# A change to a kernel

A Trainium2 kernel in raw Bass. Each change is traced through the code before it is run; then its result is given, and at the end why.

## The inputs

From the reference program:

~~~python
kernel_name = 'mk_gnn_preln_d4_gnn_r8_e872c0'
~~~

The reference program's inputs, by name, type and shape:

~~~text
x: float32 [12500, 64]
src: int32 [400000]
dst: int32 [400000]
edge_attr_32: float32 [400000, 32]
L0_gnn_W1: float32 [128, 64]
L0_gnn_b1: float32 [64]
L0_gnn_W2: float32 [64, 64]
L0_gnn_b2: float32 [64]
L1_gnn_W1_l: float32 [64, 128]
L1_gnn_b1: float32 [128]
L1_gnn_W1_r: float32 [64, 128]
L1_gnn_W2_l: float32 [128, 64]
L1_gnn_b2: float32 [64]
L1_gnn_W2_r: float32 [128, 64]
L2_gnn_W1: float32 [96, 128]
L2_gnn_b1: float32 [128]
L2_gnn_W2: float32 [128, 64]
L2_gnn_b2: float32 [64]
L2_gnn_W3: float32 [128, 128]
L2_gnn_b3: float32 [128]
L2_gnn_W4: float32 [128, 64]
L2_gnn_b4: float32 [64]
~~~

## The kernel

This version passes the check below. Parts that the changes do not touch are left out, as marked.

~~~python
import numpy as np
import concourse.bass as bass
from concourse import mybir
from contextlib import ExitStack
F32 = mybir.dt.float32
BF16 = mybir.dt.bfloat16
I32 = mybir.dt.int32
I16 = mybir.dt.int16
U8 = mybir.dt.uint8
F16 = mybir.dt.float16
ALU = mybir.AluOpType
ACT = mybir.ActivationFunctionType
AX = mybir.AxisListType.X
PART = 128
NODES, D = 12500, 64
# ... lines 16 to 18 left out
BLOCKS = -(-NODES // PART)
# ... lines 20 to 24 left out
ITERS = -(-(TILES + BLOCKS - 1) // UNROLL)
# ... lines 26 to 29 left out
MAP_CHUNKS = MAPPED // PART
STEP_COLS = MAPPED + UNROLL
CLERKS = 125
GRAINS = 16
PARTS_G = 15
CH = 7
CHUNKS = BLOCKS // CH
# ... lines 37 to 57 left out
REAL_CHUNKS = NODES_PAD // GROUP // PART
CODE = 4
NO_CODE = 500
BATCH = 4
# ... lines 62 to 64 left out
PER_CLERK = CHUNKS * PARTS_G
TILE_WORDS = 2 * PART + 1
ADJ_BLOCKS = ITERS * SLOTS * SLOT_G * GROUP // PART
HALF_B = BLOCKS // 2
# ... lines 69 to 81 left out
SPAN_BLOCKS = 2 * SRC_G
STRIPS = 7
FIRST_B = (0, 4 * SPAN_BLOCKS)
COUNT_B = (4 * SPAN_BLOCKS, BLOCKS - 4 * SPAN_BLOCKS)
TAIL_UNITS = BLOCKS - UNITS
TAIL_STATIC = TAIL_UNITS - 6 * STRIPS
DONE_TILE = SLOT * (CYCLE + LAG - 2)
NEAR_EARLY = 46
# ... lines 90 to 95 stand in the diff
    ctx = ExitStack()
    with ctx:
        def sb(name, shape, dt=F32, stack=ctx):
            return stack.enter_context(nc.sbuf_tensor(name, shape, dt))
        def dram(name, shape, dt=F32):
            return nc.dram_tensor(name, shape, dt).ap()
        ctx.enter_context(nc.allow_non_contiguous_dma(reason="a few single words for each partition"))
# ... lines 103 to 108 left out
        def S(name):
            name = FINISHED[name][0] if name in FINISHED else OTHER_BRANCH.get(name, name)
            if name not in sems:
                sems[name] = ctx.enter_context(nc.semaphore(name))
            return sems[name]
        def earlier(name):
            return FINISHED[name][1]
        adjacency = [dram(f"adjacency{k}", (ADJ_BLOCKS, PART, COUNT_B[k] * PART), BF16) for k in range(2)]
# ... lines 117 to 168 left out
        def acc(width):
            return big[:, 0:(BLOCKS + 1) * width].rearrange("p (g f) -> p g f", f=width)
        def split(width, n):
            words = n * 3 * width // 2
            return big[:, ACC_WORDS:ACC_WORDS + words].bitcast(BF16).rearrange("p (g k f) -> p g k f", k=3, f=width)
# ... lines 174 to 177 left out
        ps = ctx.enter_context(nc.psum_tensor("ps", [PART, 8, 512], F32))
# ... lines 179 to 182 left out
        def code_bufs(a):
# ... lines 184 to 186 left out
            return dict(hot=codes[:, 0:GROUP_CHUNKS * PART], low=codes[:, GROUP_CHUNKS * PART:2 * GROUP_CHUNKS * PART],
                        got=got, near_i=a("near_i", [PART, ADJ_BLOCKS + 1], I32), near_cur=a("near_cur", [PART, 1], I32), near_got=a("near_got", [PART, GRAINS], I32), bad=a("bad", [PART, REAL_CHUNKS]), sum=a("bad_sum", [PART, 1]), late=a("late", [PART, 1]), wide=a("wide", [PART, 2]), after=a("after", [PART, HALF_B - 1]),
# ... lines 189 to 195 left out
        def prep_bufs(a):
# ... lines 197 to 200 left out
            return dict(ends=big[:, 0:2 * TILES].bitcast(I32).rearrange("p (k t) -> p k t", k=2), st_idx=a("st_idx", [PART, 2, MAP_CHUNKS], I16),
# ... lines 202 to 204 left out
                        first=a("first", [CLERKS, PER_CLERK], I32), high_i=a("high_i", [CLERKS, PER_CLERK], I32),
# ... lines 206 to 218 left out
        def ring_bufs(a):
            return dict(adj=a("ring", [PART, 2, BLOCKS, PART], BF16))
# ... lines 221 to 232 left out
        PAIR = dict(cat=rows_w[:, 0:2 * PART].rearrange("p (b f) -> p b f", b=2), catT=rows_w[:, 2 * PART:4 * PART],
                    h1T=rows_w[:, 4 * PART:6 * PART], sums=rows_w[:, 6 * PART:6 * PART + 2 * (D + 1)].rearrange("p (b f) -> p b f", b=2),
                    inv=rows_w[:, 7 * PART + 16:7 * PART + 18],
                    spare=rows_w[:, 8 * PART:8 * PART + 2 * CH * D].rearrange("p (b g f) -> p b g f", b=2, f=D), z=squares)
        TURN = dict(hc=rows_w[:, 0:PART].rearrange("p (b f) -> p b f", b=2), hT=rows_w[0:D + 1, PART:3 * PART],
                    rst=rows_w[:, 3 * PART:5 * PART].rearrange("p (b f) -> p b f", b=2),
                    sums=rows_w[:, 5 * PART:6 * PART].rearrange("p (b f) -> p b f", b=2),
# ... lines 240 to 254 left out
        NODE = dict(strip=node_w(0, 2 * strip_words).bitcast(BF16).rearrange("p (b o h j) -> p b o h j", b=2, o=2, j=PART),
# ... lines 256 to 271 left out
        SUM, L1, L2R, RING = (stage(m) for m in (sum_bufs, l1_bufs, l2_pre_bufs, ring_bufs))
# ... lines 273 to 290 left out
        DENSE = {"l1a": 0, "l1b": 1, "l3": 2}
        def node_at(node, c, j):
            if j >= LAG:
                node(c - 1, j - LAG)
            elif j < NODE_STAGES - LAG:
                node(c - 2, j + LAG)
        def cycles(eng, slot, node, unit, spans=((0, LOOPED),)):
# ... lines 298 to 305 left out
            for first, last in spans:
                with eng.Fori(first, last) as g:
                    with eng.Fori(0, SPAN // 2) as i:
                        for j in range(CYCLE):
                            slot(g * SPAN + i + DENSE_FROM, j)
                            unit(g, i, j, 0, first)
                            node_at(node, g * SPAN + i + DENSE_FROM, j)
                    for j in range(CYCLE):
                        slot(g * SPAN + (SPAN // 2 + DENSE_FROM), j)
                        unit(g, SPAN // 2, j, 1, first)
                        node_at(node, g * SPAN + (SPAN // 2 + DENSE_FROM), j)
                    with eng.Fori(SPAN // 2 + 1, SPAN) as i:
                        for j in range(CYCLE):
                            slot(g * SPAN + i + DENSE_FROM, j)
                            unit(g, i, j, 2, first)
# ... lines 321 to 335 left out
        def tail_node(node, t):
            if t < NODE_STAGES - LAG:
                node(HALF_B - 2, t + LAG)
            elif t < 2 * NODE_STAGES - LAG:
                node(HALF_B - 1, t - (NODE_STAGES - LAG))
# ... lines 341 to 347 left out
        def _(sp):
            sp.dma_start(MP["ends"][:, :, :], A["tile_ends"].unsqueeze(0).to_broadcast([PART, 2, TILES])).then_inc(S("ends_spread"), 16)
            sp.dma_start(MP["first"][:, :], A["grains"]).then_inc(S("grains_loaded"), 16)
# ... lines 351 to 393 left out
            for k, word in enumerate((step_rows[0:1, SEAM_TO:SEAM_TO + 1], step_rows[0:1, SEAM_FROM:SEAM_FROM + 1],
# ... lines 395 to 417 left out
            def store_part(b, part):
                if part == 0:
                    sp.wait_ge(S("l0_evac"), b * 16 + 16)
                half, count = part // 2, COUNT_B[part // 2] // 2
                first = part % 2 * count
                sp.dma_start(adjacency[half][bass.ds(b, 1), :, first * PART:(first + count) * PART].rearrange("o p f -> (o p) f"),
                             adj_out[:, bass.ds(b % 2, 1), FIRST_B[half] + first:FIRST_B[half] + first + count, :]
# ... lines 425 to 453 left out
                         .to_broadcast([PART, D])).then_inc(S("carry_loaded"), 16)
            for part in range(4):
                store_part(ADJ_BLOCKS - 1, part)
            sp.wait_ge(S("adj_stored"), 4 * 16 * ADJ_BLOCKS)
            sp.dma_start(x_sb[:, 0:BLOCKS - 1, :],
                         A["x"][0:(BLOCKS - 1) * PART, :].rearrange(blocked, p=PART)).then_inc(S("x_loaded"), 16)
            sp.wait_ge(S("x_zeroed"), 2)
# ... lines 461 to 469 stand in the diff
                for k in range(4):
                    half(0, k, layer != "l1b")
# ... lines 472 to 478 stand in the diff
                _, tiles = nc.values_load_multi_w_load_instructions(
                    tile_row[0:1, bass.ds(i * UNROLL + s * SLOT, SLOT)], engines=[sp.engine], min_val=0, max_val=TILES - 1,
                    skip_runtime_bounds_check_because="tile_row is clamped to TILES - 1 when it is made")
                if not isinstance(i, int) or i:
                    sp.wait_ge(S("l2_pre"), i * SLOTS + (s + 1 - SLOTS))
                for k in range(SLOT):
                    sp.dma_start(L2E["ea"][:, s, k, :], A["edge_attr_T"][bass.ds(tiles[k], 1), :, :]
                                 .rearrange("o f e -> (o f) e")).then_inc(S(f"l2_ea{s}"), 16)
            bad = bad_groups(sp)
            with sp.If(bad == 0):
                sp.dma_start(masks[:, 0, :].bitcast(I32), A["slot_first"].unsqueeze(0).to_broadcast([PART, EVEN_COLS // SLOT])
                             ).then_inc(S("ends_spread"), 16)
                adjacency_blocks("l1a")
                adjacency_blocks("l1b")
# ... lines 493 to 507 left out
                def strip(g, i, j, part, first):
                    n, half = j - 2, int(first * SPAN_BLOCKS >= FIRST_B[1])
                    if 0 <= n < UNITS:
                        w, group, v = unit_of(g, i, n, part)
                        sp.wait_ge(S("l3_unit"), w + 1)
                        load_strip(NODE["strip"][:, n % 2, :, :, :], half, group, v).then_inc(S(f"l3_strip{n % 2}"), 16)
                def load_strip(strip, half, group, v):
                    return sp.dma_start(strip.rearrange("p o h j -> p o (h j)"),
                                        adjacency[half][bass.ds(v * 2, 2), :, bass.ds((group - FIRST_B[half] // SRC_G) * (SRC_G * PART), SRC_G * PART)]
                                        .rearrange("o p f -> p o f"))
                edge = FIRST_B[1] // SPAN_BLOCKS
                cycles(sp, slot, lambda p, j: None, strip, ((0, edge), (edge, LOOPED)))
                sp.wait_ge(S("l2_added"), 2 * EVEN)
                def last_strip(t, k):
# ... lines 522 to 524 left out
                    elif t >= STRIPS - 2:
# ... lines 526 to 556 left out
        def _(pool):
# ... lines 558 to 569 left out
            def gathers0():
                for first, last, near in ((0, NEAR_LOOPED, True), (NEAR_LOOPED, ADJ_BLOCKS, False)):
                    with pool.Fori(first, last) as b:
# ... lines 573 to 583 left out
            def near_early(first, last):
                for b in range(max(first, NEAR_LOOPED), min(last, BLOCKS)):
                    nc.gpsimd.indirect_dma_start(out=GRP["near"][:, b, :], out_offset=None, in_=dst_grains,
                                                 in_offset=bass.IndirectOffsetOnAxis(GRP["near_i"][:, b:b + 1], 0)).then_inc(S("near_got"), 16)
            def gathers(layer, table, width, turn=0):
                ready = turn * (ITERS + 1) * SLOTS
                with pool.Fori(0, ITERS) as i:
                    for s in range(SLOTS):
                        pool.wait_ge(S(f"{layer}_idx"), i * SLOTS + (ready + s + 1))
                        pool.sem_inc(S("pool_begun"), 1)
                        for k in range(SLOT):
                            nc.gpsimd.indirect_dma_start(
                                out=rows[:, s, k, 0:width], out_offset=None, in_=table,
                                in_offset=bass.IndirectOffsetOnAxis(idx[:, s, k:k + 1], 0)).then_inc(S(f"{layer}_rows{s}"), 16)
# ... lines 598 to 637 left out
            with pool.If(bad == 0):
                pool.wait_ge(S("adj_used"), 2 * 2 * BLOCKS)
# ... lines 640 to 656 left out
        def _(act):
            def indices(layer, i, s):
                nc.scalar.copy(idx[:, s, :], src_st[:, bass.ds(i * UNROLL + s * SLOT, SLOT)]).then_inc(S(f"{layer}_idx"), 1)
            def standard_deviation(layer):
                act.wait_ge(S("variance"), NORMS.index(layer) + 1)
# ... lines 662 to 682 left out
            for t in range(MAP_BATCHES):
                act.wait_ge(S("map_turned"), t + 1)
                width = min(BATCH, MAP_CHUNKS - t * BATCH) * PART
                cols = slice(t * BATCH * PART, t * BATCH * PART + width)
                nc.scalar.copy(src_st[:, cols], ps[:, 2 * (t % 2), 0:width])
                nc.scalar.copy(rel_st[:, cols], ps[:, 2 * (t % 2) + 1, 0:width]).then_inc(S("map_done"), 1)
# ... lines 689 to 699 left out
            for t in range(GROUP_BATCHES):
                act.wait_ge(S("group_turned"), t + 1)
                width = min(BATCH, REAL_CHUNKS - t * BATCH) * PART
                cols = slice(t * BATCH * PART, t * BATCH * PART + width)
                nc.scalar.copy(GRP["hot"][:, cols], ps[:, 4 + 2 * (t % 2), 0:width])
                nc.scalar.copy(GRP["low"][:, cols], ps[:, 5 + 2 * (t % 2), 0:width]).then_inc(S("group_done"), 1)
# ... lines 706 to 746 left out
            def sums(layer):
                used = DENSE[layer] * ITERS * SLOTS
                for s in range(SLOTS):
                    indices("sum", 0, s)
                with act.Fori(0, ITERS) as i:
                    for s in range(SLOTS):
                        act.wait_ge(S("sum_sum"), i * SLOTS + (used + s + 1))
# ... lines 754 to 789 left out
            with act.If(bad == 0):
                with act.Fori(0, HALF_B) as m:
                    act.wait_ge(S("l1_cat"), m + 1)
                    nc.scalar.copy(PAIR["catT"], ps[:, 2, 0:2 * PART]).then_inc(S("l1_catT"), 1)
                    act.wait_ge(S("l1_hid"), m + 1)
                    nc.scalar.activation(PAIR["h1T"], ps[:, 3, 0:2 * PART], ACT.Relu, bias=b1_col[:, :]).then_inc(S("l1_h1T"), 1)
                act.wait_ge(S("l1_y"), HALF_B)
                z_pieces = split(D, BLOCKS)
                for c in range(CHUNKS + 1):
                    if c < CHUNKS:
                        g = slice(c * CH, (c + 1) * CH)
                        nc.scalar.copy(z_pieces[:, g, 0, :], PAIR["z"][:, g, :]).then_inc(S("z_top"), 1)
                    if c:
                        g = slice((c - 1) * CH, c * CH)
                        act.wait_ge(S("z_rest"), earlier("z_rest") + c)
                        nc.scalar.copy(z_pieces[:, g, 1, :], PAIR["spare"][:, (c - 1) % 2, :, :]).then_inc(S("z_mid"), 1)
# ... lines 806 to 811 left out
                act.wait_ge(S("r_stored"), 16 * HALF_B)
# ... lines 813 to 842 left out
                act.wait_ge(S("l3_x"), HALF_B)
                nc.scalar.dma_start(out[(BLOCKS - 2) * PART:(BLOCKS - 1) * PART, :], x_sb[:, BLOCKS - 2, :]).then_inc(S("out_stored"), 16)
                nc.scalar.dma_start(out[(BLOCKS - 1) * PART:, :], x_sb[0:LAST_ROWS, BLOCKS - 1, :]).then_inc(S("out_stored"), 16)
                act.wait_ge(S("out_stored"), 16 * (HALF_B + 1))
# ... lines 847 to 902 left out
        def _(dve):
# ... lines 904 to 951 left out
            link(vec.tensor_scalar(GRP["after"][:, :], iota_f[:, 0:HALF_B - 1], float(2 * PART), float(2 * PART), ALU.mult, ALU.add))
            link(vec.tensor_tensor(GRP["after"][:, :], MP["ends"][:, 0, DONE_TILE:TILES:SLOT * CYCLE], GRP["after"][:, :], ALU.is_lt))
# ... lines 954 to 1008 left out
                link(vec.tensor_tensor_scan(MP["before"][:, 1:], MP["ones"][:, 0:BLOCKS], ps[:, 6, 0:BLOCKS], 0.0, ALU.mult, ALU.add))
# ... lines 1010 to 1018 left out
            def centred(layer):
# ... lines 1020 to 1026 left out
                vec.tensor_reduce(small[:, 1, :], first_squares, AX, ALU.add).then_inc(S("variance"), 1)
                dve.wait_ge(S("deviation"), NORMS.index(layer) + 1)
# ... lines 1029 to 1032 left out
            def clear(layer, width, turn=0):
                vec.memset(big[:, 0:(BLOCKS + 1) * width], 0.0).then_inc(S(f"{layer}_cleared"), 1)
                dve.wait_ge(S(f"{layer}_cleared"), turn + 1)
# ... lines 1036 to 1045 left out
            def add_up(layer, width, i, s, bank, m):
                got = blocks_of(i, s)
                for k in range(SLOT):
                    target = acc(width)[:, bass.ds(got[k], 1), :].rearrange("p o f -> p (o f)")
                    vec.tensor_tensor(target, target, bank[:, k * width:(k + 1) * width], ALU.add).then_inc(S(f"{layer}_added"), 1)
                    dve.wait_ge(S(f"{layer}_added"), m * SLOT + k + 1)
# ... lines 1052 to 1092 left out
            for t in range(GROUP_BATCHES):
                count = min(BATCH, REAL_CHUNKS - t * BATCH)
                chunks = slice(t * BATCH, t * BATCH + count)
# ... lines 1096 to 1147 left out
            def one_hots0(b, s, one_hots, codes, at, width):
                groups = bass.ds(b * (DEPTH * SLOT_G) + (s + 1) * SLOT_G, SLOT_G)
                return vec.tensor_tensor(one_hots[:, (s + 1) % 2, :, :],
                                         ps[:, 3, at:at + width].unsqueeze(1).to_broadcast([PART, SLOT_G, width]),
                                         codes[:, groups].unsqueeze(2).to_broadcast([PART, SLOT_G, width]), ALU.is_equal)
# ... lines 1153 to 1182 left out
            link(vec.tensor_reduce(GRP["in_tile"][:, :], test, AX, ALU.add))
            link(vec.tensor_tensor(test, near, ids, ALU.is_equal))
            link(vec.tensor_reduce(GRP["own"][:, :], test, AX, ALU.add))
# ... lines 1186 to 1232 left out
            def centre1(c):
                g, norm = slice(c * CH, (c + 1) * CH), [TAIL["norm"][:, c % 2, k, :] for k in range(4)]
                link(vec.tensor_tensor(x_sb[:, g, :], x_sb[:, g, :], acc(D)[:, g, :], ALU.add))
                link(vec.tensor_reduce(norm[0], x_sb[:, g, :], AX, ALU.add))
# ... lines 1237 to 1239 left out
                vec.tensor_reduce(norm[1], TAIL["squares"], AX, ALU.add).then_inc(S("l1a_variance"), 1)
# ... lines 1241 to 1246 left out
            def rest1(c):
                g = slice(c * CH, (c + 1) * CH)
                if c:
                    dve.wait_ge(S("piece"), 4 * c)
                dve.wait_ge(S("tail_top"), earlier("tail_top") + c + 1)
                vec.tensor_tensor(TAIL["spare"], h_sb[:, g, :], h_pieces[:, g, 0, 0:D], ALU.subtract).then_inc(S("tail_rest"), 1)
            def last1(c):
                g = slice(c * CH, (c + 1) * CH)
                dve.wait_ge(S("tail_mid"), earlier("tail_mid") + c + 1)
                vec.tensor_tensor(h_pieces[:, g, 2, 0:D], TAIL["spare"], h_pieces[:, g, 1, 0:D], ALU.subtract).then_inc(S("piece"), 4)
            def sums(layer, width):
                done = DENSE[layer] * ITERS * SLOTS
                clear("sum", width, DENSE[layer])
                for s in range(SLOTS):
                    one_hot(SUM["oh"][:, s, :, :], rel_st, 0, s).then_inc(S("sum_oh"), 1)
                with dve.Fori(0, ITERS) as i:
                    for s in range(SLOTS):
                        dve.wait_ge(S("sum_sum"), i * SLOTS + (done + s + 1))
                        add_up("sum", width, i, s, ps[:, s, :], i * SLOTS + (done + s))
                        one_hot(SUM["oh"][:, s, :, :], rel_st, i + 1, s).then_inc(S("sum_oh"), 1)
            def pieces_of(width, g, value, spare, count):
                t = split(width, BLOCKS)
                piece = [t[:, g, k, 0:D] for k in range(3)]
                for k, step in enumerate((
                        lambda: vec.tensor_copy(piece[0], value),
                        lambda: vec.tensor_tensor(spare, value, piece[0], ALU.subtract),
                        lambda: vec.tensor_copy(piece[1], spare),
                        lambda: vec.tensor_tensor(piece[2], spare, piece[1], ALU.subtract))):
                    step().then_inc(S("piece"), 1)
                    dve.wait_ge(S("piece"), count * 4 + k + 1)
            def block_sums(layer, width):
                with dve.Fori(0, HALF_B) as i:
                    for b in range(2):
                        dve.wait_ge(S("adj_used"), i * 4 + (DENSE[layer] * 2 * BLOCKS + 2 * b + 2))
                        vec.tensor_reduce(acc(width)[:, bass.ds(i * 2 + b, 1), :].rearrange("p o f -> p (o f)"),
                                          ps[:, b, 0:3 * width].rearrange("p (k f) -> p f k", k=3), AX, ALU.add
                                          ).then_inc(S("adj_summed"), 1)
                dve.wait_ge(S("adj_summed"), (DENSE[layer] + 1) * BLOCKS)
# ... lines 1285 to 1299 left out
                if c < CHUNKS:
                    centre1(c)
            last1(CHUNKS - 1)
            dve.wait_ge(S("piece"), 4 * CHUNKS)
            link(vec.memset(rows[:, :, :, D:D + 1], 1.0))
            dve.sem_inc(S("sum_nodes"), 1)
            def node_pair(i):
                pair = bass.ds(i * 2, 2)
# ... lines 1308 to 1315 stand in the diff
                                  ).then_inc(S("l1_degree"), 1)
                dve.wait_ge(S("l1_degree"), i * 2 + 1)
                dve.sem_inc(S("dve_begun"), 1)
                vec.reciprocal(PAIR["inv"], PAIR["inv"]).then_inc(S("l1_degree"), 1)
                dve.wait_ge(S("l1_degree"), i * 2 + 2)
                vec.tensor_copy(deg_inv[:, pair], PAIR["inv"])
                vec.tensor_tensor(PAIR["cat"][:, :, 0:D], PAIR["sums"][:, :, 0:D], broadcast(PAIR["inv"], [PART, 2, D]), ALU.mult)
                vec.tensor_copy(PAIR["cat"][:, :, D:2 * D], h_sb[:, pair, :]).then_inc(S("l1_nodes"), 1)
            def z_pair(m):
                dve.wait_ge(S("l1_zy"), m + 1)
                zy = ps[:, 4, 0:4 * D].rearrange("p (b f) -> p b f", b=2)
                vec.tensor_copy(PAIR["z"][:, bass.ds(m * 2, 2), :], zy[:, :, 0:D])
                vec.tensor_tensor(h_sb[:, bass.ds(m * 2, 2), :], zy[:, :, D:2 * D],
                                  b2_row[:, :].unsqueeze(1).to_broadcast([PART, 2, D]), ALU.add).then_inc(S("l1_y"), 1)
            def update_pair(i):
# ... lines 1331 to 1337 stand in the diff
                vec.tensor_tensor(TURN["sums"], TURN["sums"], broadcast(deg_inv[:, pair], [PART, 2, D]), ALU.mult).then_inc(S("l2_pair"), 1)
                vec.tensor_tensor(x, x, h_sb[:, pair, :], ALU.add).then_inc(S("l2_pair"), 1)
                dve.wait_ge(S("l2_pair"), i * 9 + 2)
                vec.tensor_tensor(x, x, TURN["sums"], ALU.add).then_inc(S("l2_pair"), 1)
                dve.wait_ge(S("l2_pair"), i * 9 + 3)
                dve.sem_inc(S("dve_begun"), 1)
                vec.tensor_reduce(norm[0], x, AX, ALU.add).then_inc(S("l2_pair"), 1)
                dve.wait_ge(S("l2_pair"), i * 9 + 4)
# ... lines 1346 to 1351 left out
                vec.tensor_reduce(norm[1], TURN["squares"], AX, ALU.add).then_inc(S("l2_variance"), 1)
# ... lines 1353 to 1371 left out
            order = [slice(c * CH, (c + 1) * CH) for c in reversed(range(CHUNKS))]
            def means2(n):
                g = order[n]
# ... lines 1375 to 1379 left out
            def update2(n):
                g = order[n]
# ... lines 1382 to 1387 left out
                link(vec.tensor_reduce(norm[0], x, AX, ALU.add))
# ... lines 1389 to 1391 left out
                link(vec.tensor_reduce(norm[1], L2P["squares"], AX, ALU.add))
                dve.sem_inc(S("l3_variance"), 1)
            def sources3(n):
                g = order[n]
                h, norm = h_sb[:, g, :], L2P["norm"][:, n % 2, :, :]
                dve.wait_ge(S("l3_deviation"), n + 1)
                link(vec.reciprocal(norm[:, 3, :], norm[:, 2, :]))
                link(vec.scalar_tensor_tensor(h, h, 0.0, broadcast(norm[:, 3, :], [PART, CH, D]), ALU.max, ALU.mult))
                pieces_of(D, g, h, L2P["spare"][:, :, :], 2 * CHUNKS + n)
# ... lines 1401 to 1407 stand in the diff
                dve.wait_ge(S("l1_y"), HALF_B)
                z_pieces = split(D, BLOCKS)
                for c in range(CHUNKS + 1):
                    if c < CHUNKS:
                        g = slice(c * CH, (c + 1) * CH)
                        if c >= 2:
                            dve.wait_ge(S("piece"), 4 * (CHUNKS + c - 1))
                        dve.wait_ge(S("z_top"), earlier("z_top") + c + 1)
                        vec.tensor_tensor(PAIR["spare"][:, c % 2, :, :], PAIR["z"][:, g, :], z_pieces[:, g, 0, :], ALU.subtract).then_inc(S("z_rest"), 1)
                    if c:
                        g = slice((c - 1) * CH, c * CH)
                        dve.wait_ge(S("z_mid"), earlier("z_mid") + c)
                        vec.tensor_tensor(z_pieces[:, g, 2, :], PAIR["spare"][:, (c - 1) % 2, :, :], z_pieces[:, g, 1, :], ALU.subtract
                                          ).then_inc(S("piece"), 4)
# ... lines 1422 to 1431 left out
                first, block = masks[:, 0, :], masks[:, 1, :]
                link(vec.tensor_scalar(block.bitcast(I32), first.bitcast(I32), PART.bit_length() - 1, None, ALU.logical_shift_right))
                vec.tensor_copy(block_row[0:1, 0:EVEN_COLS // SLOT], block[0:1, :].bitcast(I32))
                link(vec.scalar_tensor_tensor(first, block.bitcast(I32), -float(PART), first.bitcast(I32), ALU.mult, ALU.add))
                link(vec.tensor_scalar(block, first, iota_p[:, :], None, ALU.is_gt))
                link(vec.tensor_scalar(first, first, iota_p[:, :], None, ALU.is_le))
# ... lines 1438 to 1440 left out
                with dve.Fori(3, HALF_B) as i:
# ... lines 1442 to 1472 left out
                def slot(c, j):
# ... lines 1474 to 1478 left out
                    if isinstance(c, int) and c == 1 and j < CHUNKS:
                        ins = vec.memset(L2N["sums"][:, j * CH:(j + 1) * CH, :], 0.0)
                        if j == CHUNKS - 1:
                            ins.then_inc(S("l3_sum"), 1)
                def reduced(w, k):
                    dve.wait_ge(S("l3_unit"), w + 3)
                    vec.tensor_reduce(L2N["part"][:, k, :, :], ps[:, 2 + k, 0:6 * D].rearrange("p (o k f) -> p o f k", o=2, k=3), AX, ALU.add
                                      ).then_inc(S("l3_part"), 1)
                def totalled(w, k, v):
                    dve.wait_ge(S("l3_sum"), w + 1)
                    reduced(w, k)
                    total = L2N["sums"][:, bass.ds(v * 2, 2), :]
                    dve.wait_ge(S("l3_part"), w + 3)
                    vec.tensor_tensor(total, total, L2N["part"][:, k, :, :], ALU.add).then_inc(S("l3_sum"), 1)
                def summed(g, i, j, part, first):
# ... lines 1494 to 1497 left out
                def node(p, j):
# ... lines 1499 to 1509 left out
                    if j == 6:
# ... lines 1511 to 1515 left out
                        then(vec.tensor_reduce(norm[0], x, AX, ALU.add), 3)
                    if j == 7:
# ... lines 1518 to 1520 left out
                        vec.tensor_reduce(norm[1], NODE["squares"], AX, ALU.add).then_inc(S("l3_variance"), 1)
# ... lines 1522 to 1525 left out
                    if j == 10:
                        piece = [NODE["pieces"][:, pair, k * D:(k + 1) * D] for k in range(3)]
                        then(vec.tensor_copy(piece[0], h), 9)
                        then(vec.tensor_tensor(L2N["spare"][:, :, :], h, piece[0], ALU.subtract), 10)
                        then(vec.tensor_copy(piece[1], L2N["spare"][:, :, :]), 11)
                        vec.tensor_tensor(piece[2], L2N["spare"][:, :, :], piece[1], ALU.subtract).then_inc(S("l3_pair"), 1)
                cycles(dve, slot, node, summed)
                slot(CYCLES + 1, 0)
                def last_unit(t, k):
# ... lines 1535 to 1541 left out
                    vec.tensor_tensor(x, x, L2N["sums"][:, pair, :], ALU.add).then_inc(S("l3_sum"), 1)
# ... lines 1543 to 1554 left out
            with dve.Else():
                sums("l1a", D + 1)
# ... lines 1557 to 1587 left out
                vec.tensor_reduce(small[:, 1, :], squares, AX, ALU.add).then_inc(S("variance"), 1)
                dve.wait_ge(S("deviation"), NORMS.index("l2") + 1)
# ... lines 1590 to 1630 left out
        def _(pe):
            mm = nc.tensor.matmul
# ... lines 1633 to 1635 left out
            mm(ps[:, 0, 0:1], MP["tri"][:, 0, :], MP["cols"][:, 4:5], start=True, stop=True).then_inc(S("block_summed"), 1)
            pe.wait_ge(S("block_cols"), 2)
            mm(ps[:, 0, 1:2], MP["tri"][:, 1, :], MP["cols"][:, 6:7], start=True, stop=True).then_inc(S("block_summed"), 1)
            pe.wait_ge(S("block_cols"), 3)
            mm(ps[:, 4, 0:BLOCKS], MP["ones"][:, :], MP["diag"][:, 0:BLOCKS], start=True, stop=True).then_inc(S("block_summed"), 1)
            for m in range(MAP_MMS):
# ... lines 1642 to 1645 left out
                mm(ps[0:1, 2 * (m % 2) + 1, 0:MAP_COLS], ones_col, begun[:, cols], start=True, stop=True).then_inc(S("steps_summed"), 1)
# ... lines 1647 to 1663 left out
            mm(ps[:, 7, 0:BLOCKS], MP["ones"][:, :], MP["before"][:, 0:BLOCKS], start=False, stop=True).then_inc(S("nodes_counted"), 1)
# ... lines 1665 to 1669 left out
            def q_chunk(c, b, first=False):
                pe.wait_ge(S("l0_h"), c + 1)
                if not first:
# ... lines 1673 to 1681 left out
                for k in range(CH):
                    ins = mm(turned(PART, 2 + 2 * b, k), L0["hT"][:, b, k * PART:(k + 1) * PART], w_pq[:, :], start=True, stop=True)
                ins.then_inc(S("l0_pq"), 1)
            q_chunk(0, 0, first=True)
# ... lines 1686 to 1689 left out
            for t in range(MAP_BATCHES):
# ... lines 1691 to 1694 left out
                for c in range(t * BATCH, min((t + 1) * BATCH, MAP_CHUNKS)):
                    for k, edges in enumerate((GRP["got"][:, c, 0:PART], GRP["got"][:, c, 1 + PART:])):
                        ins = nc.tensor.transpose(turned(PART, 2 * (t % 2) + k, c % BATCH), edges.bitcast(F32), ident[:, :])
                ins.then_inc(S("map_turned"), 1)
            for t in range(GROUP_BATCHES):
# ... lines 1700 to 1712 left out
                if t == 1:
                    pe.wait_ge(S("fold_turned"), 1)
                    mm(ps[:, 0, 0:HID], MP["foldT"][:, 0:PART], w3_a[:, :], start=True, stop=True)
                    mm(ps[0:D + 1, 0, HID:2 * HID], MP["foldT"][:, PART:], w3_a[:, :], start=True, stop=True).then_inc(S("folded"), 1)
            pe.wait_ge(S("group_done"), GROUP_BATCHES)
            def blocks0(i, s):
                _, got = nc.values_load_multi_w_load_instructions(
                    block_row[:, bass.ds(i * UNROLL + s * SLOT, SLOT)], engines=[pe.engine], min_val=0, max_val=BLOCKS,
                    skip_runtime_bounds_check_because="block_row is clamped to BLOCKS when it is made")
                return got
            def expand0(n, s, got):
# ... lines 1724 to 1726 left out
                for k in range(SLOT):
                    for piece in range(3):
                        ins = mm(ps[:, 0, k * D:(k + 1) * D], L0E["ohT"][:, s % 2, k * PART:(k + 1) * PART],
                                 p_split[:, bass.ds(got[k], 1), piece, :].rearrange("p o f -> p (o f)"),
                                 start=piece == 0, stop=piece == 2)
# ... lines 1732 to 1743 left out
            def msg0(m, s, i):
# ... lines 1745 to 1747 left out
                mm(ps[:, 2, 0:PAIRS_E], w_msg[:, :], L0E["pre"][:, s % 2, :], start=True, stop=True).then_inc(S("l0_msg"), 1)
# ... lines 1749 to 1758 left out
            def build0(i, s, pair):
# ... lines 1760 to 1763 left out
                for g in range(pair * HALF_G, (pair + 1) * HALF_G):
                    at = (g % 2) * GROUP_COLS
                    ins = mm(ps[:, 4 + g // 2, at:at + HOT], ADJ["oh_low"][:, s % 2, g, :], ADJ["oh_hot"][:, s % 2, g, :],
                             start=True, stop=True)
                ins.then_inc(S("l0_built"), 1)
            def slot0(i, s):
# ... lines 1770 to 1773 left out
                ahead = blocks0(i + (s + 1) // SLOTS, (s + 1) % SLOTS)
                pairs0(n, s, i)
                expand0(n + 1, s + 1, ahead)
# ... lines 1777 to 1789 left out
            mm(ps[0:1, 0, 511:512], GRP["sum"][:, :], ones_col, start=True, stop=True).then_inc(S("bad_total"), 1)
            def sums(layer, width):
                turn = DENSE[layer]
                with pe.Fori(0, ITERS) as i:
                    for s in range(SLOTS):
                        pe.wait_ge(S(f"sum_rows{s}"), i * (16 * SLOT) + 16 * SLOT * (turn * ITERS + 1))
                        pe.wait_ge(S("sum_oh"), i * SLOTS + (turn * (ITERS + 1) * SLOTS + s + 1))
                        for k in range(SLOT):
                            ins = mm(ps[:, s, k * width:(k + 1) * width], SUM["oh"][:, s, k, :], rows[:, s, k, 0:width],
                                     start=True, stop=True)
                        ins.then_inc(S("sum_sum"), 1)
            def hidden_turn(m):
# ... lines 1802 to 1804 left out
                for k in range(2):
                    ins = nc.tensor.transpose(turned(PART, 2, k), PAIR["cat"][:, k, :], ident[:, :])
                ins.then_inc(S("l1_cat"), 1)
            def hidden(m):
                pe.wait_ge(S("l1_catT"), m + 1)
                mm(ps[:, 3, 0:2 * PART], w1_cat[:, :], PAIR["catT"], start=True, stop=True).then_inc(S("l1_hid"), 1)
            def hidden_out(m):
# ... lines 1812 to 1814 left out
                for k in range(2):
                    ins = mm(turned(PART, 4, k), PAIR["h1T"][:, k * PART:(k + 1) * PART], w2_cat[:, :], start=True, stop=True)
# ... lines 1817 to 1823 left out
            def source_out(m):
                pe.wait_ge(S("l2_hT_out"), m + 1)
                for k in range(2):
                    ins = mm(turned(PART, 3, k), TURN["hT"][:, k * PART:(k + 1) * PART], w_r[:, :], start=True, stop=True)
                ins.then_inc(S("l2_r"), 1)
            def block_sums(layer, width, between=()):
                t = split(width, BLOCKS)
                def half(i, k, first):
                    pe.wait_ge(S(f"adj_half{k}"), i * 16 + (DENSE[layer] * HALF_B * 16 + 16))
                    if k % 2 == 0 and not first:
# ... lines 1834 to 1848 stand in the diff
                            between[k - 1](i - 1)
                for work in between:
                    work(HALF_B - 1)
            def pre2(n, s, i, loads=SLOT):
                pe.wait_ge(S(f"l2_ea{s}"), i * (16 * loads) + 16 * loads)
                if not isinstance(n, int) or n >= 2:
                    pe.wait_ge(S("l2_joined"), n - 1)
                for k in range(SLOT):
                    ins = mm(ps[:, s % 2, k * HID:(k + 1) * HID], L2E["ea"][:, s, k, :], w_e[:, :], start=True, stop=True)
                ins.then_inc(S("l2_pre"), 1)
            def sum2(m, s, i):
# ... lines 1860 to 1863 left out
                for k in range(SLOT):
                    ins = mm(ps[:, 4 + s % 2, k * HID:(k + 1) * HID], L2E["oh"][:, s, k, :], L2E["act"][:, s, k, :],
# ... lines 1866 to 1877 left out
            def update2(n):
# ... lines 1879 to 1881 left out
                for k in range(CH):
                    ins = mm(ps[:, 6 + n % 2, k * D:(k + 1) * D], L2P["gT"][:, k * PART:(k + 1) * PART], w4[:, :], start=True, stop=True)
                ins.then_inc(S("l2_out"), 1)
            def hidden2(n):
# ... lines 1886 to 1888 left out
                for b in range(2):
                    mm(ps[:, 4 + b, 0:CH_N // 2], w_fold[:, :], L2P["mT"][:, halves[b]], start=True, stop=False)
                    ins = mm(ps[:, 4 + b, 0:CH_N // 2], w3_h[:, :], L2P["hT"][:, halves[b]], start=False, stop=True)
                ins.then_inc(S("l2_g"), 1)
            bad = bad_groups(pe)
            with pe.If(bad == 0):
                block_sums("l1a", D + 1, (hidden_turn, hidden, hidden_out))
                block_sums("l1b", D, (source_turn, source_out))
                pe.wait_ge(S("r_staged"), HALF_B)
# ... lines 1898 to 1900 left out
                def sum_even(m, s):
# ... lines 1902 to 1905 left out
                    for k in range(SLOT):
                        ins = mm(ps[:, 4 + s % 2, 0:HID], L2E["oh"][:, s, k, :], L2E["act"][:, s, k, :], start=k == 0, stop=k == SLOT - 1)
# ... lines 1908 to 1921 left out
                def node_unit(k, w, strip, group):
                    pe.wait_ge(S("l3_part"), w + 1)
                    for o in range(2):
                        for h in range(SRC_G):
                            ins = mm(ps[:, 2 + k, o * 3 * D:(o + 1) * 3 * D], strip[:, o, h, :],
# ... lines 1927 to 1929 left out
                def unit(g, i, j, part, first):
# ... lines 1931 to 1938 left out
                def node(p, j):
# ... lines 1940 to 1947 left out
                    if j == 3:
# ... lines 1949 to 1951 left out
                        mm(ps[:, 7, 0:2 * PART], w_fold[:, :], NODE["mT"], start=True, stop=False)
                        mm(ps[:, 7, 0:2 * PART], w3_h[:, :], NODE["hT"], start=False, stop=True).then_inc(S("l2_g"), 1)
                    if j == 5:
                        pe.wait_ge(S("l2_gT"), p + 2)
                        for k in range(2):
                            ins = mm(ps[:, 7, 2 * PART + k * D:2 * PART + (k + 1) * D], NODE["gT"][:, k * PART:(k + 1) * PART], w4[:, :],
# ... lines 1958 to 1964 left out
                for t in range(TAIL_STATIC):
                    if t == BLOCKS // 2 - UNITS:
                        pe.wait_ge(S("l3_pair"), HALF_B)
# ... lines 1968 to 1972 left out
            with pe.Else():
                pe.wait_ge(S("sum_nodes"), 1)
                sums("l1a", D + 1)
                pe.wait_ge(S("sum_added"), STEPS)
                with pe.Fori(0, CHUNKS) as c:
# ... lines 1978 to 1982 left out
                    for b in range(2):
                        ins = mm(ps[:, 2 + b, 0:CH_N // 2], w1_cat[:, :], L1["catT"][:, b * CH_N // 2:(b + 1) * CH_N // 2],
# ... lines 1985 to 1987 left out
                    for k in range(CH):
                        ins = mm(turned(PART, 4, k), L1["h1T"][:, k * PART:(k + 1) * PART], w2_cat[:, :], start=True, stop=True)
# ... lines 1990 to 1992 left out
                sums("l1b", D)
                pe.wait_ge(S("sum_added"), 2 * STEPS)
                with pe.Fori(0, CHUNKS) as c:
# ... lines 1996 to 2001 left out
                    for k in range(CH):
                        ins = mm(turned(PART, 2, k), L2R["hT"][:, k * PART:(k + 1) * PART], w_r[:, :], start=True, stop=True)
# ... lines 2004 to 2054 left out
~~~

## The check

Each version is built for the chip and then run in the instruction-level simulator with its race detector on. The run must end, and the outputs must be finite and agree with the reference within bounds. A version can fail by a data race, a semaphore race, a deadlock, NaN or inf, wrong values, a read of memory that it has not written, or a refusal by the build. The simulator fills memory that was never written with NaN and refuses most reads of bytes that still belong to an earlier tile.

## Change 1, to the kernel above

~~~diff
--- before.py
+++ after.py
@@ -90,6 +90,7 @@
 NEAR_FIRST = 13
 NEAR_LOOPED = BLOCKS - NEAR_EARLY
 NEAR_A_WAIT = 3
+AHEAD_AT = (9, 11)
 MAP_COLS = 416
 MAP_MMS = MAPPED // MAP_COLS
 def gnn_kernel(nc, A, out):
@@ -461,9 +462,9 @@
             sp.dma_start(x_sb[0:LAST_ROWS, BLOCKS - 1, :], A["x"][(BLOCKS - 1) * PART:, :]).then_inc(S("x_loaded"), 16)
             def adjacency_blocks(layer):
                 used = DENSE[layer] * 2 * BLOCKS
-                def half(b, k, first):
+                def half(b, k, first, turn=None):
                     if not first:
-                        sp.wait_ge(S("adj_used"), b * 2 + (used + k - 3))
+                        sp.wait_ge(S("adj_used"), b * 2 + (used + (k if turn is None else turn) - 3))
                     sp.dma_start(RING["adj"][:, k // 2, FIRST_B[k % 2]:FIRST_B[k % 2] + COUNT_B[k % 2], :].rearrange("p h j -> p (h j)"),
                                  adjacency[k % 2][bass.ds(b + k // 2, 1), :, :].rearrange("o p f -> (o p) f")
                                  ).then_inc(S(f"adj_half{k}"), 16)
@@ -472,7 +473,11 @@
                 if layer == "l1b":
                     sp.wait_ge(S("piece"), 4 * 2 * CHUNKS)
                     sp.dma_start(edges, A["edges_T"].rearrange("k p t -> p k t")).then_inc(S("ends_spread"), 16)
-                with sp.Fori(1, HALF_B) as i:
+                swapped = 3 if layer == "l1a" else 2
+                for i in range(1, swapped):
+                    for turn, k in enumerate((0, 2, 1, 3)):
+                        half(i * 2, k, False, turn)
+                with sp.Fori(swapped, HALF_B) as i:
                     for k in range(4):
                         half(i * 2, k, False)
             def attributes(i, s):
@@ -1308,8 +1313,8 @@
                 if not isinstance(i, int):
                     dve.wait_ge(S("l1_nodes"), i)
                 for b in range(2):
-                    dve.wait_ge(S("adj_used"), i * 4 + 2 * b + 2)
-                    vec.tensor_reduce(PAIR["sums"][:, b, :], ps[:, b, 0:3 * (D + 1)].rearrange("p (k f) -> p f k", k=3), AX, ALU.add
+                    dve.wait_ge(S("adj_used"), i * 4 + (4 if isinstance(i, int) and i < 2 else 2 * b + 2))
+                    vec.tensor_reduce(PAIR["sums"][:, b, :], ps[:, 5 + b if isinstance(i, int) and i == 1 else b, 0:3 * (D + 1)].rearrange("p (k f) -> p f k", k=3), AX, ALU.add
                                       ).then_inc(S("adj_summed"), 1)
                 dve.wait_ge(S("adj_summed"), i * 2 + 2)
                 vec.tensor_scalar(PAIR["inv"], PAIR["sums"][:, :, D:D + 1].rearrange("p b o -> p (b o)"), 1.0, None, ALU.max
@@ -1331,7 +1336,7 @@
                 pair = bass.ds(i * 2, 2)
                 x, norm, cen = x_sb[:, pair, :], [TURN["norm"][:, k, :] for k in range(4)], TURN["cen"]
                 for b in range(2):
-                    dve.wait_ge(S("adj_used"), i * 4 + (DENSE["l1b"] * 2 * BLOCKS + 2 * b + 2))
+                    dve.wait_ge(S("adj_used"), i * 4 + (DENSE["l1b"] * 2 * BLOCKS + (4 if isinstance(i, int) and i == 0 else 2 * b + 2)))
                     vec.tensor_reduce(TURN["sums"][:, b, :], ps[:, b, 0:3 * D].rearrange("p (k f) -> p f k", k=3), AX, ALU.add
                                       ).then_inc(S("adj_summed"), 1)
                 dve.wait_ge(S("adj_summed"), i * 2 + (DENSE["l1b"] * BLOCKS + 2))
@@ -1401,7 +1406,9 @@
             chain[1] = chain[0]
             with dve.If(bad == 0):
                 node_pair(0)
-                with dve.Fori(1, HALF_B) as i:
+                node_pair(1)
+                z_pair(0)
+                with dve.Fori(2, HALF_B) as i:
                     node_pair(i)
                     z_pair(i - 1)
                 z_pair(HALF_B - 1)
@@ -1834,15 +1841,53 @@
                         pe.wait_ge(S("adj_summed"), i * 2 + (DENSE[layer] * BLOCKS + k // 2 - 1))
                     for h in range(COUNT_B[k % 2]):
                         source = FIRST_B[k % 2] + h
-                        if first and k < 2 and layer != "l3" and source % CH == 0:
-                            pe.wait_ge(S("piece"), 4 * (DENSE[layer] * CHUNKS + 1 + source // CH))
                         ins = mm(ps[:, k // 2, 0:3 * width], RING["adj"][:, k // 2, source, :],
                                  t[:, source, :, :].rearrange("p k f -> p (k f)"),
                                  start=source == 0, stop=source == BLOCKS - 1)
                     ins.then_inc(S("adj_used"), 1)
-                for k in range(4):
-                    half(0, k, True)
-                with pe.Fori(1, HALF_B) as i:
+                def ahead(i, k):
+                    pe.wait_ge(S(f"adj_half{k}"), i * 16 + (DENSE[layer] * HALF_B * 16 + 16))
+                    for h in range(COUNT_B[k % 2]):
+                        source = FIRST_B[k % 2] + h
+                        ins = mm(ps[:, 5 + k // 2, 0:3 * width], RING["adj"][:, k // 2, source, :],
+                                 t[:, source, :, :].rearrange("p k f -> p (k f)"),
+                                 start=source == 0, stop=source == BLOCKS - 1)
+                    ins.then_inc(S("adj_used"), 1)
+                def chunks():
+                    for c in range(CHUNKS):
+                        for k in range(4):
+                            if c * CH == FIRST_B[k % 2]:
+                                pe.wait_ge(S(f"adj_half{k}"), DENSE[layer] * HALF_B * 16 + 16)
+                        pe.wait_ge(S("piece"), 4 * (DENSE[layer] * CHUNKS + 1 + c))
+                        for b in range(2):
+                            for source in range(c * CH, (c + 1) * CH):
+                                ins = mm(ps[:, b, 0:3 * width], RING["adj"][:, b, source, :],
+                                         t[:, source, :, :].rearrange("p k f -> p (k f)"),
+                                         start=source == 0, stop=source == BLOCKS - 1)
+                            if (c + 1) * CH in (FIRST_B[1], BLOCKS):
+                                ins.then_inc(S("adj_used"), 1)
+                        if layer == "l1a" and c in AHEAD_AT:
+                            ahead(1, 2 * AHEAD_AT.index(c))
+                if layer == "l3":
+                    for k in range(4):
+                        half(0, k, True)
+                else:
+                    chunks()
+                if layer == "l1a" and between:
+                    ahead(1, 1)
+                    between[0](0)
+                    ahead(1, 3)
+                    between[1](0)
+                    for k in range(4):
+                        half(2, k, k < 3)
+                        if k == 0:
+                            between[2](0)
+                        else:
+                            between[k - 1](1)
+                    looped = 3
+                else:
+                    looped = 1
+                with pe.Fori(looped, HALF_B) as i:
                     for k in range(4):
                         half(i, k, False)
                         if 0 < k <= len(between):
~~~

### Trace

1. The diff, hunk by hunk.
   - `AHEAD_AT = (9, 11)`: new constant, naming chunk indices.
   - SP `half` gains `turn`. The wait on `adj_used` becomes `b * 2 + (used + turn - 3)` for the first unrolled pairs. Load order is (0, 2, 1, 3) for pairs 1 and 2 in "l1a" and for pair 1 in "l1b". Touches `RING["adj"]` and `adj_half0..3`.
   - DVE `node_pair`: pairs 0 and 1 wait for `i * 4 + 4`. Pair 1 reads banks 5 and 6.
   - DVE `update_pair`: pair 0 waits for base + 4.
   - DVE main order: `node_pair(0)`, `node_pair(1)`, `z_pair(0)`, then a loop from 2.
   - PE `block_sums`: the `piece` wait leaves `half`. `ahead` writes banks 5 and 6. `chunks` interleaves the two blocks of pair 0 in banks 0 and 1. Pairs 1 and 2 are unrolled in "l1a".

2. Numbers. NODES 12500 over 128 gives BLOCKS = 98, CHUNKS = 14, HALF_B = 49. The line that sets SRC_G is left out. `FIRST_B[1]` is 8 × SRC_G, and `c * CH == FIRST_B[k % 2]` needs a multiple of 7 below 98, so 56 is the only value with which the second halves are ever waited for. Then COUNT_B = (56, 42), and half k = 0 or 2 covers sources 0..55 while k = 1 or 3 covers 56..97. DENSE["l1a"] is 0, so the `adj_used` base is 0.

3. PE, "l1a", in program order, counting `adj_used`. In `chunks`, the increment stands under `if (c + 1) * CH in (FIRST_B[1], BLOCKS)`, which is c = 7 and c = 13.
   - c = 7: block 0 first half → 1, block 1 first half → 2.
   - c = 9: `ahead(1, 2 * AHEAD_AT.index(9))` = `ahead(1, 0)` ends in `ins.then_inc(S("adj_used"), 1)` → 3.
   - c = 11: `ahead(1, 2)` → 4.
   - c = 13: block 0 second half → 5, block 1 second half → 6.
   - `ahead(1, 1)` → 7, `ahead(1, 3)` → 8.
   - `half(2, 0..3)` → 9, 10, 11, 12.
   
   The total for three pairs is 12, so the loop from 3 starts on the usual count.

4. Can `ahead(1, 0)` be reached, or does it wait for ever? It waits `adj_half0` ≥ 32. SP issues that second load after `adj_used` ≥ 4 + 0 − 3 = 1, met at c = 7. `ahead(1, 2)` needs `adj_half2` ≥ 32, whose load waits for ≥ 2, also met at c = 7. No cycle here. Sources 0..55 need pieces of chunks 0..7, and c = 9 has already waited `piece` for 10 chunks.

5. Are the ring slots free when SP refills them for pair 1? SP waits by turn: k = 0 at 1, k = 2 at 2, k = 1 at 3, k = 3 at 4. The first two match the counts in step 3, because the halves 0 and 2 of pair 0 are consumed at 1 and 2. The third does not. Its destination is `RING["adj"][:, 0, 56:98, :]`, still holding block 0's second half, and the last reader of that half posts count 5. Count 3 is posted by `ahead(1, 0)` at c = 9, when chunks 10 to 13 (sources 70..97) are still to be read by `RING["adj"][:, b, source, :]`. Nothing else stands between the wait and `sp.dma_start`: `if not first: sp.wait_ge(...)` is the only wait in SP's `half`. So the DMA write of slot 0 and PE's later matmul reads of it are unordered.

6. Does a semaphore elsewhere order them? PE's remaining chunk waits are on `piece` and, at c = 8 only, on `adj_half1` and `adj_half3` at 16. The refill raises `adj_half1` to 32, which PE awaits only in `ahead(1, 1)`, after c = 13. No edge from the chunk 10..13 reads to the DMA exists. The same holds for k = 3: its wait is 4, met by `ahead(1, 2)` at c = 11, while slot 1's chunks 12 and 13 (sources 84..97) are still unread.

7. Is DVE's reading of pair 0 closed by its new wait? `node_pair(0)` waits `adj_used` ≥ 0 + 4, then reduces `ps[:, 0, ...]` and `ps[:, 1, ...]`. Count 4 comes after `ahead(1, 2)` at c = 11. Chunks 12 and 13 still accumulate into banks 0 and 1 with `stop=source == BLOCKS - 1`. But DVE's program order also matters: DVE produces `piece` for all 14 chunks before it reaches `node_pair`, through `last1(CHUNKS - 1)` and `dve.wait_ge(S("piece"), 4 * CHUNKS)`. That shows the pieces are ready, not that PE has multiplied with them. PE may still be in chunk 12 or 13 when DVE reads. The Trainium skill's PSUM page says that a TensorE write and a VectorE read of one bank and quadrant at once raise a collision, so this is a second unordered pair, and the sum could also be partial.

8. Pair 1's read. `node_pair(1)` waits for 4 + 4 = 8, which is `ahead(1, 3)`'s increment; TensorE matmuls complete in program order by the Trainium skill's TensorE page, so banks 5 and 6 are finished. That wait is sound.

9. Pair 2's refill on SP: 8 + turn − 3 gives 5, 6, 7, 8 for k = 0, 2, 1, 3. The consumers of pair 1 post k0 at 3, k2 at 4, k1 at 7, k3 at 8. All four waits are at or after their consumer, so only pair 1's refill is short.

10. "l1b": no `ahead` runs, since the guard is `layer == "l1a"`. Counts relative to the base are 1, 2 at c = 7 and 3, 4 at c = 13, for halves 0, 2, 1, 3. SP's waits 1, 2, 3, 4 and `update_pair(0)`'s base + 4 match exactly. This layer's new order holds, which shows that the waits fit a count without the two interleaved increments.

11. Pair 2 on PE calls `half(2, k, k < 3)`, so k = 0 and k = 2 skip the `adj_summed` wait before rewriting banks 0 and 1. The cover would be `between[0](0)`, whose waits are left out. This is not needed for the verdict.

12. Weighing. The refill of slot 0's second half at count 3 against chunk 10..13 reads is missing an ordering edge on every schedule, and it arises first, during "l1a" pair 0. The bank 0 and 1 read at count 4 follows it. Either could also give wrong numbers, but the race detector should report the unordered accesses. No deadlock appears on the printed lines. The forecast is a data race.

Verdict before the run: it fails with a data race (chance of passing: 3 in 100).

### Result

The version failed with a data race.

~~~text
RaceCondition: Single-core race (core 0)
WRITE(ring) without proper synchronization with prior op READ(ring) which is PE instruction #20994, but this WRITE is only synchronized with PE instructions through #20993. The current op is SDMA packets on HWDGE queue of SP (qSPDynamicHW) engines 0,1,2,3,4,5,6,7,8,9,10,11,12,13,14,15 (#1677 on engine 0).
Prior Instruction I-21646 :  PE Matmult wait:S[piece]>=44 out=[dt.float32@ps_set:[[4096, 128], [1, 195]]] in=[dt.bfloat16@big_set+26520:[[31980, 128], [1, 195]], dt.bfloat16@ring_set+8960:[[25088, 128], [1, 128]]] start_tensor_calc=False stop_tensor_calc=False tile_size=(128, 128) tile_position=(0, 0) 
Current Instruction I-387 :  SP DMACopy wait:S[adj_used]>=3 out=[dt.bfloat16@ring_set+7168:[[25088, 128], [1, 5376]]] in=[dt.bfloat16@adjacency1_set+1376256:[[5376, 128], [1, 5376]]] queue=qSPDynamicHW mode=Copy oob_is_err=True cce_op=AluOpType.bypass single_packet=False ant_dge_precooked=True  update:S[adj_half1]+=16
~~~

## Trying a fix

Steps 5 and 6 found this: I-387 writes from 7168 = 56 × 128 after `adj_used` ≥ 3, while I-21646, at `piece` ≥ 44, reads 8960 = 70 × 128, chunk 10's first source. Waits of 5 and 6 are needed; step 7's DVE wait needs 6 too.

~~~diff
--- before.py
+++ after.py
@@ -477,5 +477,5 @@
                 for i in range(1, swapped):
                     for turn, k in enumerate((0, 2, 1, 3)):
-                        half(i * 2, k, False, turn)
+                        half(i * 2, k, False, turn + (2 if layer == "l1a" and i == 1 and turn > 1 else 0))
                 with sp.Fori(swapped, HALF_B) as i:
                     for k in range(4):
@@ -1314,5 +1314,5 @@
                     dve.wait_ge(S("l1_nodes"), i)
                 for b in range(2):
-                    dve.wait_ge(S("adj_used"), i * 4 + (4 if isinstance(i, int) and i < 2 else 2 * b + 2))
+                    dve.wait_ge(S("adj_used"), i * 4 + (6 - 2 * i if isinstance(i, int) and i < 2 else 2 * b + 2))
                     vec.tensor_reduce(PAIR["sums"][:, b, :], ps[:, 5 + b if isinstance(i, int) and i == 1 else b, 0:3 * (D + 1)].rearrange("p (k f) -> p f k", k=3), AX, ALU.add
                                       ).then_inc(S("adj_summed"), 1)
~~~

Pair 1's refills in "l1a" now wait for 1, 2, 5 and 6, the counts of their last readers, and `node_pair(0)` waits for 6, `node_pair(1)` still for 8. PE reaches 6 with only halves 0 and 2 of pair 1 loaded, so no new cycle appears. Pair 2 and "l1b" keep their counts. The remaining risk is that rewriting banks 0 and 1 for pair 2 rests on `hidden_turn(0)`, whose left-out wait is likely on `l1_nodes`. Chance of passing: 85 in 100.

The patched version passed the check.

The run confirms both edits together, not on a chip; neither was tested alone, so the DVE one is not proven by itself. The patch cures the fault: the refills wait for their last readers' counts, and the order of loads, `ahead` and the unrolled pairs stay. It gives up the early start of pair 1's second-half refills, which was the fault, and of `node_pair(0)`'s reads of banks 0 and 1, which step 7 found unordered. The forecast's remark on `hidden_turn(0)` is a guess at left-out lines.

## Why change 1 failed

The rule comes from the code's own counts: a wait that frees a ring half has to reach the count that the half's last reader posts, unless another edge orders the refill after that reader. Before the change PE posted halves 0 to 3 in order, and SP's formula gave 1, 2, 3 and 4 for pair 1, each the count of its own reader. The two increments of `ahead` broke that match.

A chip is exposed too: the Trainium skill's architecture page says that engines synchronize only through semaphores, so a matmul could multiply with block 2's adjacency.

The trace in hindsight. Step 5 decided it, and step 6 excluded another ordering edge. Step 7's second fault, DVE reading banks 0 and 1 at count 4, was never run to a message; the patched version removes it together with the first, so no run shows it alone. Step 11 rested on left-out lines, and the patch does not touch that PE call. The patched version passed with it as it stands, which does not show which wait covers it. The message bears out step 2's value 56.

To carry over. When work that increments a counting semaphore is interleaved into an existing sequence, list the counts in the producer's program order and compare every wait on it with the count that it needs: the last reader's before a refill, the last writer's before a read.
